# A change to a kernel

A Trainium2 kernel in raw Bass. Each change is traced through the code before it is run; then its result is given, and at the end why.

## The inputs

From the reference program:

~~~python
kernel_name = 'mk_flamingo_gated_d2_seqx_r4_02cdb5'
~~~

The reference program's inputs, by name, type and shape:

~~~text
x: float32 [16, 256, 256]
ctx_1024: float32 [16, 256, 256]
mask_B_ik0: int32 [16]
g_xattn: float32 [2]
g_ffn: float32 [2]
L0_xattn_Wq: float32 [256, 256]
L0_xattn_Wk: float32 [256, 256]
L0_xattn_Wv: float32 [256, 256]
L0_xattn_bv: float32 [256]
L0_xattn_Wo: float32 [256, 256]
L0_xattn_bo: float32 [256]
L0_ffn_gate_w: float32 [8, 256]
L0_ffn_up_w: float32 [8, 256, 256]
L0_ffn_up_b: float32 [8, 256]
L0_ffn_down_w: float32 [8, 256, 256]
L0_ffn_down_b: float32 [8, 256]
L0_ffn_sh_up_w: float32 [256, 256]
L0_ffn_sh_up_b: float32 [256]
L0_ffn_sh_down_w: float32 [256, 256]
L0_ffn_sh_down_b: float32 [256]
L1_xattn_W_q: float32 [256, 256]
L1_xattn_W_k: float32 [256, 256]
L1_xattn_W_v: float32 [256, 256]
L1_xattn_W_o: float32 [256, 256]
L1_ffn_Wp: float32 [256, 256]
L1_ffn_sim_matrix: float32 [8, 256]
L1_ffn_temperature: float32 []
L1_ffn_W1: float32 [8, 256, 1024]
L1_ffn_b1: float32 [8, 1024]
L1_ffn_W2: float32 [8, 1024, 256]
L1_ffn_b2: float32 [8, 256]
~~~

## The kernel

This version passes the check below. Parts that the changes do not touch are left out, as marked.

~~~python
from contextlib import ExitStack, nullcontext
import concourse.bass as bass
from concourse import mybir
P = 128
F32 = mybir.dt.float32
F32R = mybir.dt.float32r
BF16 = mybir.dt.bfloat16
I32 = mybir.dt.int32
U32 = mybir.dt.uint32
ALU = mybir.AluOpType
ACT = mybir.ActivationFunctionType
AX_X = mybir.AxisListType.X
# ... lines 13 to 15 left out
class Step:
    def __init__(self, pair, off, count):
        self.pair, self.off, self.count = pair, off, count
    def at(self, d):
        return self.pair * 2 + (self.off + d)
    def half(self, d):
        return self.pair + (self.off + d) // 2
    def par(self, d):
        return (self.off + d) % 2
    def has(self, d):
        return not isinstance(self.pair, int) or 0 <= self.at(d) < self.count
# ... lines 27 to 41 left out
def need(eng, sem, value, base=0):
    if isinstance(value, int) and value <= 0:
        return
    eng.wait_ge(sem, value + base)
# ... lines 46 to 50 left out
class Resident:
    def __init__(self, nc, ctx, tokens, width):
        def sb(name, shape, dt):
            return ctx.enter_context(nc.sbuf_tensor(name, shape, dt))
# ... lines 55 to 57 left out
        self.rows_sent = [[ctx.enter_context(nc.semaphore(f"rows_sent{layer}{n}")) for n in range(2)] for layer in range(2)]
# ... lines 59 to 61 left out
def clear_semaphores(nc, ctx_sems):
    with nc.Block() as block:
        @block.gpsimd
        def _(pool):
            for s in ctx_sems:
                pool.sem_clear(s)
def setup_phase(nc, keep, g_xattn, g_ffn):
    with ExitStack() as ctx:
# ... lines 70 to 74 left out
        def _(sp):
            for n, g in enumerate((g_xattn, g_ffn)):
                row = g.rearrange("(a n) -> a n", a=1)
                sp.dma_start(gates[:, 2 * n:2 * n + 2], row.to_broadcast((P, 2))).then_inc(gates_loaded, 16)
        @block.scalar
        def _(act):
# ... lines 81 to 83 left out
        def _(pool):
# ... lines 85 to 91 left out
TS = 256
# ... lines 93 to 102 left out
class Routed:
    def __init__(self, nc, ctx, layer, tokens, D, F):
        tag = f"t{layer}_"
        def sb(name, shape, dt=F32):
            return ctx.enter_context(nc.sbuf_tensor(tag + name, shape, dt))
# ... lines 108 to 115 left out
class ExpertWeights:
    def __init__(self, nc, ctx, layer, D, F):
        tag = f"t{layer}_"
        def sb(name, shape, dt=F32):
            return ctx.enter_context(nc.sbuf_tensor(tag + name, shape, dt))
        def sem(name):
            s = ctx.enter_context(nc.semaphore(tag + name))
            self.all_sems.append(s)
            return s
# ... lines 125 to 133 left out
    def load_first(self, eng, up_w, down_w, down_b):
# ... lines 135 to 137 left out
        eng.dma_start(self.down_bias[:], row.to_broadcast((P,) + tuple(down_b.shape))).then_inc(self.bias_loaded, 16)
def layer_phase(nc, keep, routed, layer, x_in, ctx_in, lens, weights, biases, F, up_b, gate, shared, load_experts, xs, x_acc):
    B, S, D = ctx_in.shape
    H, HD = 16, D // 16
    KC, TC = D // P, S // P
    causal = soft = layer == 0
    scale = HD ** -0.5
    PAIRS = ((0, 0), (1, 0), (2, 0), (0, 1), (1, 1), (0, 2))
    STACK = HD * len(PAIRS)
# ... lines 147 to 152 stand in the diff
    NP = 2 * GH
    PAD = VW - HD
    gate_col = layer
# ... lines 156 to 158 left out
    R = region_rows(tokens)
# ... lines 160 to 162 left out
    GW = E if soft else D + E
    J = tokens // TS
    all_sems = []
    with ExitStack() as ctx:
        def sb(name, shape, dt=F32):
            return ctx.enter_context(nc.sbuf_tensor(f"a{layer}_" + name, shape, dt))
        def pair(name, shape, dt=F32):
            return [sb(f"{name}{n}", shape, dt) for n in range(2)]
        def rsb(name, shape, dt=F32):
            return ctx.enter_context(nc.sbuf_tensor(f"r{layer}_" + name, shape, dt))
        def sem(name):
            s = ctx.enter_context(nc.semaphore(f"a{layer}_" + name))
            all_sems.append(s)
            return s
        def sems(name):
            return [sem(f"{name}{n}") for n in range(2)]
        def rsem(name):
            s = ctx.enter_context(nc.semaphore(f"r{layer}_" + name))
# ... lines 181 to 184 left out
        assert HH * HD == P
        ctx_rows = pair("ctx_rows", [P, TC, D])
        xn = pair("xn", [P, TC, D])
        xn_t = [pair(f"xn_t{n}_", [P, KC, S], F32R) for n in range(2)]
        ctx_t = [pair(f"ctx_t{n}_", [P, KC, S], F32R) for n in range(2)]
# ... lines 190 to 195 left out
        qk = sb("qk", [P, 2 * KC, S])
        rest = sb("rest", [P, 2 * KC, S])
        parts = pair("parts", [P, 2 * KC, 3, S], BF16)
        q_stack = pair("q_stack", [P, H, S], BF16)
        k_stack = pair("k_stack", [P, H, S], BF16)
# ... lines 201 to 209 stand in the diff
        den_recip = sb("den_recip", [P, KC, S])
        heads_t = pair("heads_t", [P, KC, S])
        if causal:
            mask_st = sb("mask_st", [P, 2, P], BF16)
            mask_ts = sb("mask_ts", [P, 2, P], BF16)
            bv_rows = sb("bv_rows", [P, KC, GH, 2, HD])
            bv_cols = sb("bv_cols", [P, KC, P])
            bo_rows = sb("bo_rows", [P, D])
        else:
            lens_i = sb("lens_i", [P, B], I32)
            lens_f = sb("lens_f", [P, B])
            iota_t = sb("iota_t", [P, S])
            neg_col = sb("neg_col", [P, 1])
            valid = sb("valid", [P, S])
            mask_row = pair("mask_row", [P, S], BF16)
# ... lines 225 to 297 left out
        stage = [ctx.enter_context(nc.psum_tensor(f"a{layer}_stage{n}", [P, 512], F32)) for n in range(2)]
# ... lines 299 to 310 left out
        bo_gated = sem("bo_gated")
# ... lines 312 to 332 left out
        k_done = sem("k_done")
        v_done = sem("v_done")
        q_ready = sem("q_ready")
        k_ready = sem("k_ready")
        v_ready = sem("v_ready")
        valid_done = sem("valid_done")
# ... lines 339 to 341 left out
        parts_ready = sem("parts_ready")
        stacked = [sems(f"stacked_half{n}_") for n in range(2)]
# ... lines 344 to 351 stand in the diff
        max_stacked = [sems(f"max_stacked_half{half}_") for half in range(2)]
        scores_t_done = sem("scores_t_done")
        probs_ready = sem("probs_ready")
        pv_done = sem("pv_done")
# ... lines 356 to 394 left out
        rows_sent = keep.rows_sent[layer]
        table_step = rsem("table_step")
        x_stored = rsem("x_stored")
        if soft:
# ... lines 399 to 407 left out
        N_CONSTS = 2 if causal else 1
        N_READY = 8
# ... lines 410 to 415 stand in the diff
        def stage_view(n):
            return stage[n % 2][:].rearrange("p (c h d) -> p c d h", c=KC * KC, d=HD) if n < 2 else stage[n % 2][:]
        def x_rows(b):
            at = b * TC
            return keep.x[:, at:at + TC, :] if isinstance(b, int) else keep.x[:, bass.ds(at, TC), :]
        block = ctx.enter_context(nc.Block())
        @block.sync
        def _(sp):
# ... lines 424 to 428 left out
            if causal:
                bv, bo = biases
                sp.dma_start(ctx_rows[1][:, 0], bv.rearrange("(a d) -> a d", a=1).to_broadcast((P, D))).then_inc(consts_loaded, 16)
                sp.dma_start(bo_rows[:], bo.rearrange("(a d) -> a d", a=1).to_broadcast((P, D))).then_inc(consts_loaded, 16)
            else:
                sp.dma_start(lens_i[:], lens.rearrange("(a n) -> a n", a=1).to_broadcast((P, B))).then_inc(consts_loaded, 16)
            sp.dma_start(up_b_rows[:], up_b.rearrange("e (c p) -> (e c) p", p=P)).then_inc(r_loaded, 16)
            if soft:
# ... lines 437 to 441 left out
                sp.dma_start(sh_down_bias[:], sh_down_b.rearrange("(a d) -> a d", a=1).to_broadcast((P, D))).then_inc(r_loaded, 16)
            else:
# ... lines 444 to 446 left out
                sp.dma_start(temp[:], temperature.rearrange("(a d) -> a d", a=1).to_broadcast((P, 1))).then_inc(r_loaded, 16)
            sp.wait_ge(consts_ready, N_READY)
            if causal:
                sp.wait_ge(bv_spread, 1)
            def store_x(i):
                b = i.at(-2) if soft else i.at(-1)
                sp.wait_ge(sh_added if soft else x_updated, b + 1)
                sp.dma_start(acc_tiles[b], x_rows(b)).then_inc(x_stored, 16)
            def step(i):
                if i.has(5):
                    need(sp, stats_done, i.at(3) + 1)
                    sp.dma_start(x_rows(i.at(5)), x_tiles[i.at(5)]).then_inc(x_loaded[i.par(5)], 16)
                if i.has(4):
                    need(sp, ctx_turned, i.at(2) + 1)
                    sp.dma_start(ctx_rows[i.par(4)][:], ctx_tiles[i.at(4)]).then_inc(ctx_loaded[i.par(4)], 16)
                if i.has(2):
                    p = i.par(2)
                    need(sp, parts_ready, i.at(2) + 1)
                    for half in range(2):
                        need(sp, scores_t_done, i.at(0) * H + HH * (half + 1))
                        hs = slice(half * HH, half * HH + HH)
                        at = 0
                        for q, k in PAIRS:
                            sp.dma_start(q_stack[p][at:at + HD, hs, :], parts[p][:, half, q, :]).then_inc(stacked[half][p], 16)
# ... lines 471 to 476 stand in the diff
                    store_x(i)
            pipeline(sp, step, B, FIRST, LAST, HEAD, TAIL)
# ... lines 479 to 486 left out
        def _(pool):
            for n in range(2):
                nc.gpsimd.memset(q_stack[n][STACK:P, :, :], 1.0).then_inc(ones_filled, 1)
# ... lines 490 to 492 left out
            if causal:
# ... lines 494 to 504 left out
            else:
                nc.gpsimd.iota(iota_t[:], pattern=[[1, S]], base=0, channel_multiplier=0,
                               allow_small_or_imprecise_dtypes=True).then_inc(consts_step, 1)
                nc.gpsimd.memset(neg_col[:], NEG_LO).then_inc(consts_step, 1)
                pool.wait_ge(consts_step, 3)
                nc.gpsimd.memset(neg_col[STACK:STACK + 1, :], NEG_HI).then_inc(consts_step, 1)
                pool.wait_ge(consts_step, 4)
            nc.gpsimd.memset(var_eps[:], 1.0).then_inc(consts_ready, 1)
            def rstd_of(b):
# ... lines 514 to 517 left out
                if causal:
                    pool.wait_ge(xn_ready, b + 1)
                    if isinstance(b, int) and b == 0:
                        pool.wait_ge(bo_gated, 1)
                    nc.gpsimd.tensor_tensor(x_rows(b), x_rows(b), bo_rows[:].unsqueeze(1).to_broadcast((P, TC, D)), ALU.add).then_inc(x_biased, 1)
# ... lines 523 to 537 left out
            nc.gpsimd.affine_select(out=before16[:], in_=before16[:], compare_op=ALU.is_gt, fill=0.0, base=0,
                                    pattern=[[1, P]], channel_multiplier=-1).then_inc(r_consts_step, 1)
            nc.gpsimd.iota(pad_rows[:, :, D + 1], pattern=[[P, TT]], base=tokens, channel_multiplier=1,
# ... lines 541 to 546 stand in the diff
                pool.wait_ge(sim_step, 2)
                nc.gpsimd.tensor_tensor(sim_rnorm[:], sim_ss_min[:], minus_half[0:E, 0:1], ALU.pow).then_inc(sim_step, 1)
            def route_rstd(i):
# ... lines 550 to 558 left out
            def bias_x(i):
                b = i.at(-1)
                pool.wait_ge(r_xn_ready, b + 1)
# ... lines 562 to 567 stand in the diff
                pool.wait_ge(rows_copied, b + 1)
                for k in range(2):
                    for c in range(TC):
                        pool.indirect_dma_start(out=xs, out_offset=bass.IndirectOffsetOnAxis(ap=slot[p][:, k, c:c + 1], axis=0),
                                                in_=rows[p][:, k, c, :], in_offset=None).then_inc(rows_sent[p], 16)
            def step(i):
                if i.has(2):
                    b, p = i.at(2), i.par(2)
                    pool.wait_ge(part_hi, b + 1)
                    nc.gpsimd.tensor_tensor(rest[:], qk[:], parts[p][:, :, 0, :], ALU.subtract).then_inc(part_rest, 1)
                if not soft and i.has(-2):
                    invert_norm(i)
                if i.has(2):
                    b, p = i.at(2), i.par(2)
                    pool.wait_ge(part_mid, b + 1)
                    nc.gpsimd.tensor_tensor(parts[p][:, :, 2, :], rest[:], parts[p][:, :, 1, :], ALU.subtract).then_inc(parts_ready, 1)
                if i.has(-1):
                    route_rstd(i)
                    if soft:
# ... lines 587 to 592 stand in the diff
            for n in range(2):
                pool.wait_ge(rows_sent[n], 16 * 2 * TC * B // 2)
        @block.vector
        def _(dve):
            for n in range(2):
                nc.vector.memset(v_pad[n][:], 0.0).then_inc(consts_ready, 1)
                nc.vector.memset(k_stack[n][STACK:P, :, :], 1.0).then_inc(consts_ready, 1)
            for at, value in ((0, 0.0), (PAD, 1.0), (PAD + HD, 0.0)):
                nc.vector.memset(ones_pad[:, at:at + HD], value).then_inc(consts_ready, 1)
            dve.wait_ge(consts_ready, N_READY)
            dve.wait_ge(consts_loaded, 16 * N_CONSTS)
            if causal:
                for m in range(KC):
                    src = ctx_rows[1][:, 0, m * P:(m + 1) * P].rearrange("p (half n d) -> p half n d", half=2, d=HD)
                    for half in range(2):
                        last = nc.vector.tensor_copy(bv_rows[:, m, :, half, :], src[:, half])
                last.then_inc(bv_spread, 1)
            else:
                nc.vector.tensor_copy(lens_f[:], lens_i[:]).then_inc(bo_gated, 1)
                dve.wait_ge(bo_gated, 1)
# ... lines 613 to 629 left out
            for c in range(KC):
                for m in range(KC):
                    src = w_rows[:, 3, c, m * P:(m + 1) * P].rearrange("p (half n d) -> p half n d", half=2, d=HD)
# ... lines 633 to 635 left out
            for n in range(3):
                dve.wait_ge(w_hi_done, n + 1)
                nc.vector.tensor_tensor(w_view(w_t[1], n), stage_view(n), w_view(w_t[0], n).bitcast(F32), ALU.subtract).then_inc(w_ready, 1)
# ... lines 639 to 642 left out
            if causal:
# ... lines 644 to 646 left out
                nc.vector.tensor_scalar(bo_rows[:], bo_rows[:], keep.tanh_gates[:, gate_col:gate_col + 1], None, ALU.mult).then_inc(bo_gated, 1)
            dve.wait_ge(r_consts_ready, 1)
            dve.wait_ge(r_loaded, 16 * N_LOADS)
            if soft:
                nc.vector.tensor_scalar(sh_down[:], sh_down[:], 0.5, None, ALU.mult)
                nc.vector.tensor_scalar(sh_down_bias[:], sh_down_bias[:], keep.tanh_gates[:, ffn_gate_col:ffn_gate_col + 1], None,
                                        ALU.mult).then_inc(prep_done, 1)
            else:
                dve.wait_ge(sim_step, 3)
                nc.vector.tensor_scalar(sim_unit[:], sim_rows[:], sim_rnorm[:, 0:1], None, ALU.mult).then_inc(sim_step, 1)
                nc.vector.reciprocal(temp_recip[:], temp[:]).then_inc(prep_done, 1)
                dve.wait_ge(prep_done, 1)
# ... lines 659 to 675 stand in the diff
                dve.wait_ge(pv_done, b * GROUPS + (m + 1) * 2)
                nc.vector.reciprocal(den_recip[:, m, cols], pv[m][:, S + part * P:S + part * P + P]).then_inc(recip_done, 1)
            def divide(i, d, m):
                b, p = i.at(d), i.par(d)
                need(dve, o_done, b - 1)
                dve.wait_ge(recip_done, (b * KC + m + 1) * TC)
                nc.vector.tensor_tensor(heads_t[p][:, m, :], pv[m][:, 0:S], den_recip[:, m, :], ALU.mult).then_inc(heads_t_ready, 1)
            def update_x(i):
                b = i.at(-1)
                dve.wait_ge(o_done, b + 1)
                if causal:
                    dve.wait_ge(x_biased, b + 1)
# ... lines 688 to 700 stand in the diff
                nc.vector.tensor_tensor(lo, bank[:], hi.bitcast(F32), ALU.subtract).then_inc(ready, 1)
            def row_maxima(i, h):
                dve.wait_ge(scores_done, i.at(1) * H + h + 1)
                bank = scores[h % 2]
                if causal:
                    nc.vector.reduce_max(row_max[:, 0, h:h + 1], bank[:, 0:P], AX_X)
                    nc.vector.reduce_max(row_max[:, 1, h:h + 1], bank[:, P:3 * P], AX_X).then_inc(maxed, 1)
                else:
                    nc.vector.reduce_max(row_max[:, :, h], bank[:].rearrange("p (c t) -> p c t", c=TC), AX_X).then_inc(maxed, 1)
            def split_max(i, half):
                b = i.at(1)
                n = 2 * b + half + 1
                hs = slice(half * HH, half * HH + HH)
                dve.wait_ge(maxed, b * H + HH * (half + 1))
# ... lines 715 to 727 stand in the diff
                for c in range(TC):
                    last = nc.vector.bn_stats(r_stats[:, c, :], keep.x[:, b * TC + c, :])
                last.then_inc(r_stats_done, 1)
# ... lines 731 to 735 left out
            def route_apply(i):
                b, p = i.at(-1), i.par(-1)
                dve.wait_ge(r_rstd_done, b + 1)
                need(dve, rows_sent[p], i.half(-1) * 16 * 2 * TC)
                for c in range(TC):
                    last = nc.vector.tensor_scalar(rows[p][:, 0, c, 0:D], keep.x[:, b * TC + c, :], r_mean_var[:, c, 0:1],
                                                   r_rstd[:, c:c + 1], ALU.subtract, ALU.mult)
# ... lines 743 to 752 left out
            def pick_top(i):
                wait_apart(dve, gate_copied if soft else scores_ready, i.at(-2) + 1, consts_ready, 1)
# ... lines 755 to 757 left out
            def pick_index(i):
# ... lines 759 to 763 left out
                nc.vector.tensor_tensor(below_top[:], top[:], top[:, :, 0:1].to_broadcast((P, TC, E)), ALU.subtract).then_inc(below_done, 1)
# ... lines 765 to 776 left out
            def sum_shares(i):
# ... lines 778 to 780 left out
                if soft:
# ... lines 782 to 785 left out
                    nc.vector.tensor_tensor(share[:], exps[:, :, 0:2], exp_recip[:].unsqueeze(2).to_broadcast((P, TC, 2)), ALU.mult).then_inc(share_step, 1)
                else:
                    nc.vector.tensor_tensor(share_sum[:], exps[:, :, 0], exps[:, :, 1], ALU.add).then_inc(share_step, 1)
            def weigh_rows(i):
# ... lines 790 to 802 left out
                nc.vector.tensor_copy(rows[p][:, :, :, D + 1], token_ids[:, bass.ds(b * TC, TC)].unsqueeze(1).to_broadcast((P, 2, TC))).then_inc(rows_ready, 1)
            def place_rows(i):
# ... lines 805 to 807 left out
                nc.vector.tensor_tensor(place[:], stage[1][:, 0:TC * E].rearrange("p (c e) -> p c e", c=TC),
                                        next_row[:].unsqueeze(1).to_broadcast((P, TC, E)), ALU.add).then_inc(placed, 1)
                dve.wait_ge(placed, b + 1)
                nc.vector.tensor_tensor(next_row[:], next_row[:], stage[1][:, TC * E:TC * E + E], ALU.add).then_inc(counted, 1)
                nc.vector.tensor_tensor(place_of[:].rearrange("p k c e -> p k (c e)"), one_hot[:].rearrange("p k c e -> p k (c e)"),
                                        place[:].rearrange("p c e -> p (c e)").unsqueeze(1).to_broadcast((P, 2, TC * E)), ALU.mult).then_inc(place_picked, 1)
# ... lines 814 to 819 left out
            def bend_hidden(i):
# ... lines 821 to 823 left out
                nc.vector.scalar_tensor_tensor(out=flat[0], in0=flat[1], scalar=1.0, in1=flat[0],
                                               op0=ALU.add, op1=ALU.mult).then_inc(sh_hidden_ready, 1)
            def add_shared(i):
# ... lines 827 to 830 left out
                nc.vector.scalar_tensor_tensor(out=at, in0=stage[1][:], scalar=keep.tanh_gates[:, ffn_gate_col:ffn_gate_col + 1],
                                               in1=at, op0=ALU.mult, op1=ALU.add).then_inc(sh_added, 1)
            def step(i):
# ... lines 834 to 837 left out
                if not causal and i.has(2):
                    evac_k(i)
                for h in range(H):
                    if h == 12 and i.has(4):
# ... lines 842 to 872 stand in the diff
                    if h == 10 and i.has(-1):
# ... lines 874 to 882 stand in the diff
                    if h == 12 and soft and i.has(-2):
                        bend_hidden(i)
# ... lines 885 to 888 left out
                    if h == 14 and i.has(4):
                        ln_apply(i.at(4), i.par(4))
# ... lines 891 to 900 stand in the diff
                steps[0] += 1
                ins.then_inc(table_step, 1)
                dve.wait_ge(table_step, steps[0])
            dve.wait_ge(counted, B)
            tail_step(nc.vector.tensor_tensor(pad_slot_f[:], next_row[:].unsqueeze(2).to_broadcast((P, E, TT)),
                                              pad_offset[:].unsqueeze(1).to_broadcast((P, E, TT)), ALU.add))
            nc.vector.tensor_copy(pad_slot[:], pad_slot_f[:])
            tail_step(nc.vector.tensor_tensor(count[:], next_row[:], region_start[:], ALU.subtract))
            tail_step(nc.vector.tensor_tensor(beyond[:], count[:].unsqueeze(2).to_broadcast((P, E, J)),
                                              full_steps[:].unsqueeze(1).to_broadcast((P, E, J)), ALU.is_gt))
# ... lines 911 to 915 left out
            tail_step(nc.vector.tensor_tensor(past[:], tile_iota[:].unsqueeze(2).to_broadcast((P, tiles, E)),
                                              ends[:].unsqueeze(1).to_broadcast((P, tiles, E)), ALU.is_ge))
            tail_step(nc.vector.reduce_sum(region[:], past[:], AX_X))
            tail_step(nc.vector.tensor_tensor(past_tiles[:], past[:], n_tiles[:].unsqueeze(1).to_broadcast((P, tiles, E)), ALU.mult))
            tail_step(nc.vector.reduce_sum(first_tile[:], past_tiles[:], AX_X))
            tail_step(nc.vector.tensor_tensor(in_region[:], tile_iota[:], first_tile[:], ALU.subtract))
            tail_step(nc.vector.tensor_scalar(row_f[:], region[:], float(R), None, ALU.mult))
# ... lines 923 to 933 left out
        def _(act):
            for n in range(3):
                act.wait_ge(w_turned, n + 1)
                nc.scalar.activation(w_view(w_t[0], n), stage_view(n), ACT.Copy).then_inc(w_hi_done, 1)
            act.wait_ge(w_turned, 4)
            nc.scalar.activation(wo_t[:].rearrange("p m d -> p (m d)"), stage[1][:], ACT.Copy).then_inc(wo_ready, 1)
# ... lines 940 to 942 left out
            if causal:
                act.wait_ge(bv_turned, 1)
                nc.scalar.activation(bv_cols[:].rearrange("p m c -> p (m c)"), stage[0][:, 0:KC * P], ACT.Copy).then_inc(bv_copied, 1)
            act.wait_ge(prep_turned, 1)
            nc.scalar.activation(routed.up_bias[:], stage[0][:, 0:E * FC], ACT.Copy).then_inc(prep_copied, 1)
            act.wait_ge(prep_turned, 2)
            if soft:
                nc.scalar.activation(gate_w[:], stage[1][:, 0:KC * E].rearrange("p (k e) -> p k e", k=KC), ACT.Copy).then_inc(prep_copied, 1)
                act.wait_ge(prep_turned, 3)
                nc.scalar.activation(sh_up_bias[:], stage[0][:, 0:KC], ACT.Copy)
                nc.scalar.activation(sh_half_bias[:], stage[0][:, 0:KC], ACT.Copy, scale=0.5).then_inc(prep_copied, 1)
                act.wait_ge(prep_copied, 3)
            else:
                nc.scalar.activation(gate_w[:, :, 0:D], stage[1][:].rearrange("p (k d) -> p k d", k=KC), ACT.Copy).then_inc(prep_copied, 1)
                act.wait_ge(prep_turned, 3)
                nc.scalar.activation(sim_t[:], stage[0][:, 0:KC * E].rearrange("p (k e) -> p k e", k=KC), ACT.Copy).then_inc(prep_copied, 1)
                act.wait_ge(prep_turned, 4)
                nc.scalar.activation(gate_w[:, :, D:D + E], stage[1][:, 0:KC * E].rearrange("p (k e) -> p k e", k=KC), ACT.Copy).then_inc(prep_copied, 1)
            def evac_q(i):
# ... lines 962 to 964 left out
                nc.scalar.activation(qk[:, 0:KC, :].rearrange("p c s -> p (c s)"), stage[0][:], ACT.Copy, scale=scale).then_inc(q_ready, 1)
            def evac_k(i):
                b = i.at(2)
                act.wait_ge(k_done, b + 1)
                nc.scalar.activation(qk[:, KC:2 * KC, :].rearrange("p c s -> p (c s)"), stage[0][:], ACT.Copy).then_inc(k_ready, 1)
            def evac_v(i):
                b, p = i.at(1), i.par(1)
                act.wait_ge(v_done, b + 1)
                need(act, pv_done, (b - 1) * GROUPS)
                nc.scalar.activation(v_pad[p][:, PAD:].rearrange("p (n w) -> p n w", w=VW)[:, :, 0:HD],
                                     stage[1][:].rearrange("p (n w) -> p n w", w=HD), ACT.Copy).then_inc(v_ready, 1)
            def cut_hi(i):
                b, p = i.at(2), i.par(2)
                act.wait_ge(q_ready, b + 1)
                act.wait_ge(k_ready, b + 1)
                for half in range(2):
                    need(act, stacked[half][p], i.half(2) * 16 * STACK_DMAS)
                nc.scalar.activation(parts[p][:, :, 0, :], qk[:], ACT.Copy).then_inc(part_hi, 1)
            def cut_mid(i):
                act.wait_ge(part_rest, i.at(2) + 1)
                nc.scalar.activation(parts[i.par(2)][:, :, 1, :], rest[:], ACT.Copy).then_inc(part_mid, 1)
# ... lines 986 to 998 stand in the diff
                need(act, q_done, b - 1)
                nc.scalar.activation(xn_t[p][0][:].rearrange("p c s -> p (c s)"), stage[0][:], ACT.Copy).then_inc(xn_hi_done, 1)
            def evac_ctx(i):
                b, p = i.at(3), i.par(3)
                act.wait_ge(ctx_turned, b + 1)
                need(act, v_done, b - 1)
                nc.scalar.activation(ctx_t[p][0][:].rearrange("p c s -> p (c s)"), stage[1][:], ACT.Copy).then_inc(ctx_hi_done, 1)
            def exponentials(i, h):
                b = i.at(0)
                width = 3 * P if causal else 4 * P
                act.wait_ge(scores_t_done, b * H + h + 1)
                if h % GH == 0:
                    need(act, pv_done, b * GROUPS + h // GH - 1)
                nc.scalar.activation(probs[h % NP][:, 0:width], scores_t[h % 2][:, 0:width], ACT.Exp).then_inc(probs_ready, 1)
            def evac_gate(i):
                b = i.at(-2)
                act.wait_ge(gate_done, b + 1)
                if soft:
                    need(act, index_done, b)
                    nc.scalar.activation(raw_scores[:], stage[1][:, 0:TC * E].rearrange("p (c e) -> p c e", c=TC), ACT.Copy).then_inc(gate_copied, 1)
                else:
# ... lines 1020 to 1023 left out
                    for c in range(TC):
                        last = nc.scalar.activation(raw_scores[:, c, :], stage[c][:, D:D + E], ACT.Copy)
# ... lines 1026 to 1039 left out
            def evac_route(i):
                b = i.at(-1)
                act.wait_ge(r_xn_turned, b + 1)
# ... lines 1043 to 1051 stand in the diff
                    evac_q(i)
                if i.has(0):
                    stack_max(i, 0, 1)
                if causal and i.has(2):
                    evac_k(i)
# ... lines 1057 to 1081 stand in the diff
            pipeline(act, step, B, FIRST, LAST, HEAD, TAIL)
        @block.tensor
        def _(pe):
# ... lines 1085 to 1102 left out
            if causal:
# ... lines 1104 to 1110 left out
            if soft:
# ... lines 1112 to 1120 left out
                pe.wait_ge(bo_gated, 1)
# ... lines 1122 to 1140 left out
            def turn(bank, src, done):
                for kc in range(KC):
                    for c in range(TC):
                        last = nc.tensor.transpose(bank[:, kc * S + c * P:kc * S + c * P + P], src(c, kc), keep.ident[:])
# ... lines 1145 to 1153 left out
            def project(bank, n, cols, done):
                for c in range(TC):
                    for kc in range(KC):
                        for w, x in TERMS:
                            last = nc.tensor.matmul(bank[:, c * D:(c + 1) * D], cols[x][:, kc, c * P:(c + 1) * P], w_t[w][:, n, kc, :],
                                                    start=(kc == 0 and (w, x) == TERMS[0]), stop=(kc == KC - 1 and (w, x) == TERMS[-1]))
# ... lines 1160 to 1166 stand in the diff
            def project_q(i):
                b, p = i.at(2), i.par(2)
                pe.wait_ge(xn_t_ready, b + 1)
                need(pe, max_t_ready, 2 * i.at(0) + 1)
                need(pe, r_xn_t_ready, i.upto(-2))
                project_t(stage[0], 0, xn_t[p], q_done)
            def turn_max_late(i):
                need(pe, ctx_t_ready, i.upto(2))
                if soft:
# ... lines 1176 to 1178 left out
                need(pe, v_ready, i.upto(0))
                need(pe, x_updated, i.at(-1))
                turn_max(i, 0, 1)
            def project_k(i):
                b, p = i.at(2), i.par(2)
                pe.wait_ge(ctx_t_ready, b + 1)
                pe.wait_ge(q_ready, b + 1)
                project_t(stage[0], 1, ctx_t[p], k_done)
# ... lines 1187 to 1266 left out
            def score_head(i, h):
                b, p = i.at(1), i.par(1)
                if h % HH == 0:
                    pe.wait_ge(stacked[h // HH][p], (i.half(1) + 1) * 16 * STACK_DMAS)
                need(pe, maxed, b * H + h - 1)
                bank, q, k = scores[h % 2], q_stack[p], k_stack[p]
                at = slice(0, STACK + MASK_ROWS)
                if causal:
# ... lines 1275 to 1280 left out
                    for c in range(TC):
                        last = nc.tensor.matmul(bank[:, c * S:(c + 1) * S], q[at, h, c * P:(c + 1) * P], k[at, h, :], start=True, stop=True)
                last.then_inc(scores_done, 1)
# ... lines 1284 to 1293 stand in the diff
                    nc.tensor.matmul(bank[:, P:2 * P], k[at, h, 0:P], q[at, h, P:S], start=True, stop=True)
                    nc.tensor.matmul(bank[:, 2 * P:3 * P], keep.ident16[:], mask_ts[:, 1, :], start=True, stop=False)
                    last = nc.tensor.matmul(bank[:, 2 * P:3 * P], k[at, h, P:S], q[at, h, P:S], start=False, stop=True)
# ... lines 1297 to 1300 left out
            def mix_group(i, d, g):
                b, p = i.at(d), i.par(d)
                pe.wait_ge(probs_ready, b * H + (g + 1) * GH)
                if g == 0:
                    pe.wait_ge(v_ready, b + 1)
# ... lines 1306 to 1308 left out
                own = PAD * (1 - half)
                for what in range(2):
                    for t in range(TC):
                        first, col = (t * P, t * S) if causal else (0, t * S)
                        for n in range(GH):
                            h = g * GH + n
                            at = own + (t * H + h) * VW
                            cols = v_pad[p][:, at:at + VW] if what == 0 else ones_pad[:, own:own + VW]
                            last = nc.tensor.matmul(bank[n * VW:(n + 1) * VW, what * S + first:what * S + S], cols,
                                                    probs[h % NP][:, col:col + S - first], start=(half == 0 and what == 0 and t == 0),
                                                    stop=(half == 1 and what == 1 and t == TC - 1), tile_position=(0, n * VW))
                last.then_inc(pv_done, 1)
            def step(i):
                if i.has(2):
                    project_q(i)
                if i.has(-1):
                    mix_group(i, -1, GROUPS - 1)
# ... lines 1326 to 1329 left out
                for h in range(H):
                    if i.has(1):
                        score_head(i, h)
                    if i.has(0):
# ... lines 1334 to 1352 stand in the diff
                    if h == 13 and i.has(-1):
                        turn_route(i)
                    if h == 15 and soft and i.has(-2):
# ... lines 1356 to 1358 left out
def expert_phase(nc, keep, routed, held, layer, F, act_func, up_w, down_w, down_b, xs, x_acc):
# ... lines 1360 to 1362 left out
    KC, FC = D // P, F // P
    tiles = tile_count(tokens)
    tag = f"e{layer}_"
# ... lines 1366 to 1369 left out
    with ExitStack() as ctx:
        def sb(name, shape, dt=F32):
            return ctx.enter_context(nc.sbuf_tensor(tag + name, shape, dt))
        def sem(name):
            s = ctx.enter_context(nc.semaphore(tag + name))
            all_sems.append(s)
            return s
# ... lines 1377 to 1390 left out
        def bank(name):
            return ctx.enter_context(nc.psum_tensor(tag + name, [P, 512], F32))
        turned = bank("turned")
# ... lines 1394 to 1434 left out
        def cut_weights_lo(eng, ops, e, n):
            eng.wait_ge(w_hi_done, e + 1)
            ops.tensor_tensor(up_lo[n][:], up[n][:], up_hi[n][:].bitcast(F32), ALU.subtract).then_inc(w_cut[n], 1)
            ops.tensor_tensor(down_lo[n][:], down[n][:], down_hi[n][:].bitcast(F32), ALU.subtract).then_inc(w_cut[n], 1)
# ... lines 1439 to 1443 left out
        def _(sp):
            def load_rows(t, n):
# ... lines 1446 to 1451 left out
                sp.dma_start(xs_rows[n][:], xs[bass.ds(row, TS), :].rearrange("(c p) w -> p c w", p=P)).then_inc(xs_loaded[n], 16)
# ... lines 1453 to 1470 left out
        def _(pool):
# ... lines 1472 to 1496 left out
        def _(dve):
            def turn_out(t, n):
                dve.wait_ge(xs_turned, t + 1)
                src = turned[:, 0:KC * TS]
                if split:
                    hi, lo = (parts[n][:].rearrange("p k s -> p (k s)") for parts in (xs_hi, xs_lo))
                    nc.vector.tensor_copy(hi, src).then_inc(xs_hi_done, 1)
                    dve.wait_ge(xs_hi_done, t + 1)
                    nc.vector.tensor_tensor(lo, src, hi.bitcast(F32), ALU.subtract).then_inc(xs_t_ready, 1)
                else:
                    nc.vector.tensor_copy(xs_t[n][:].rearrange("p k s -> p (k s)"), src).then_inc(xs_t_ready, 1)
            def cut_hidden(t):
                for g in range(N_BANKS):
                    hi, lo = (x[:, g * PER_BANK:(g + 1) * PER_BANK, :].rearrange("p k s -> p (k s)") for x in (hidden_hi, hidden_lo))
                    dve.wait_ge(hidden_hi_done, N_BANKS * t + g + 1)
                    nc.vector.tensor_tensor(lo, h_bank[g][:], hi.bitcast(F32), ALU.subtract).then_inc(hidden_cut, 1)
# ... lines 1513 to 1519 left out
            def step(i):
# ... lines 1521 to 1531 left out
                nc.vector.tensor_tensor(y_biased[p][:], y_bank[:].rearrange("p (c d) -> p c d", c=TT),
                                        down_bias[:, bass.ds(e, 1), :].to_broadcast((P, TT, D)), ALU.add).then_inc(bias_added, 1)
# ... lines 1534 to 1543 left out
        def _(act):
            def round_hidden(t, g):
# ... lines 1546 to 1548 left out
                nc.scalar.activation(hidden_hi[:, g * PER_BANK:(g + 1) * PER_BANK, :].rearrange("p k s -> p (k s)"),
                                     h_bank[g][:], ACT.Copy).then_inc(hidden_hi_done, 1)
            def step(i):
                t = i.at(0)
                e = expert_of(act, t)
                for fc in range(FC):
# ... lines 1555 to 1558 left out
                    nc.scalar.activation(out, h_bank[g][:, at:at + TS], act_func,
                                         bias=routed.up_bias[:, bass.ds(e * FC + fc, 1)]).then_inc(hidden_ready, 1)
# ... lines 1561 to 1565 left out
        def _(pe):
# ... lines 1567 to 1614 left out
def gated_flamingo(nc, p, out):
    x, ctx_in, lens = p["x"], p["ctx_1024"], p["mask_B_ik0"]
    B, S, D = x.shape
# ... lines 1618 to 1647 left out
def kernel(**inputs):
# ... lines 1649 to 1658 left out
    B, S, D = inputs["x"].shape
# ... lines 1660 to 1663 left out
~~~

## The check

Each version is built for the chip and then run in the instruction-level simulator with its race detector on. The run must end, and the outputs must be finite and agree with the reference within bounds. A version can fail by a data race, a semaphore race, a deadlock, NaN or inf, wrong values, a read of memory that it has not written, or a refusal by the build. The simulator fills memory that was never written with NaN and refuses most reads of bytes that still belong to an earlier tile.

## Change 1, to the kernel above

~~~diff
--- before.py
+++ after.py
@@ -147,6 +147,7 @@
     MASK_ROWS = 0 if causal else 2
     MAX_ROW = STACK + MASK_ROWS
     HH = H // 2
+    MP = 2
     VW = 2 * HD
     GH = P // VW
     GROUPS = H // GH
@@ -201,9 +202,8 @@
         v_pad = pair("v_pad", [P, PAD + TC * H * VW])
         ones_pad = sb("ones_pad", [P, PAD + HD + PAD])
         row_max = sb("row_max", [P, TC, H])
-        max_rest = sb("max_rest", [P, TC, H])
-        max_parts = sb("max_parts", [P, TC, 2, 3, HH], BF16)
-        max_t = [pair(f"max_t{half}_", [3 * HH, S], BF16) for half in range(2)]
+        max_parts = sb("max_parts", [P, TC, 2, MP, HH], BF16)
+        max_t = [pair(f"max_t{half}_", [MP * HH, S], BF16) for half in range(2)]
         probs = [sb(f"probs{n}", [P, 512]) for n in range(NP - 4)] + [w_rows[:, n].rearrange("p c d -> p (c d)") for n in range(4)]
         wo_rows = probs[0][:].rearrange("p (o m n half d) -> p o m n half d", o=KC, m=KC, n=GH, half=2)
         wo_t = sb("wo_t", [P, KC, D])
@@ -344,8 +344,6 @@
         scores_done = sem("scores_done")
         maxed = sem("maxed")
         max_hi = sem("max_hi")
-        max_r1 = sem("max_r1")
-        max_mid = sem("max_mid")
         max_ready = sem("max_ready")
         max_turned = sem("max_turned")
         max_t_ready = sem("max_t_ready")
@@ -410,6 +408,7 @@
         N_LOADS = 6 if soft else 4
         SHARES = 5 if soft else 2
         STACK_DMAS = 2 * len(PAIRS) + (0 if causal else 1)
+        GATE_AT, O_AT, V_AT, RANK_AT, CTX_AT = (1, 4, 6, 9, 12) if soft else (2, 5, 8, 10, 13)
         FIRST, LAST, HEAD, TAIL = -3, B + 1, B + 5, 0
         def w_view(w, n):
             return w[:, n].rearrange("p c (o d h) -> p (c o) d h", o=KC, d=HD) if n < 2 else w[:, n].rearrange("p c d -> p (c d)")
@@ -471,6 +470,7 @@
                             sp.dma_start(k_stack[p][at:at + HD, hs, :], parts[p][:, KC + half, k, :]).then_inc(stacked[half][p], 16)
                             at += HD
                         if not causal:
+                            need(sp, valid_done, 2 * i.at(2) + 2)
                             row = mask_row[p][STACK:STACK + 2, :].unsqueeze(1).to_broadcast((2, HH, S))
                             sp.dma_start(k_stack[p][STACK:STACK + 2, hs, :], row).then_inc(stacked[half][p], 16)
                 if i.has(-2 if soft else -1):
@@ -541,6 +541,8 @@
                            allow_small_or_imprecise_dtypes=True).then_inc(r_consts_step, 1)
             pool.wait_ge(r_consts_step, 6)
             nc.gpsimd.memset(r_rstd[:], 1.0).then_inc(r_consts_ready, 1)
+            if not causal:
+                pool.wait_ge(bo_gated, 1)
             if not soft:
                 pool.wait_ge(sim_step, 1)
                 nc.gpsimd.tensor_scalar(sim_ss_min[:], sim_ss[:], 1e-24, None, ALU.max).then_inc(sim_step, 1)
@@ -562,6 +564,16 @@
                 if isinstance(b, int) and b == 0:
                     pool.wait_ge(prep_done, 1)
                 nc.gpsimd.tensor_tensor(x_rows(b), x_rows(b), sh_down_bias[:].unsqueeze(1).to_broadcast((P, TC, D)), ALU.add).then_inc(sh_x_biased, 1)
+            def mark_valid(i):
+                b, p = i.at(3), i.par(3)
+                n = slice(b, b + 1)
+                need(pool, k_ready, b)
+                nc.gpsimd.tensor_scalar(valid[:], iota_t[:], lens_f[:, n], None, ALU.is_lt).then_inc(valid_done, 1)
+                need(pool, stacked[1][p], i.half(3) * 16 * STACK_DMAS)
+                need(pool, valid_done, 2 * b + 1)
+                nc.gpsimd.tensor_scalar(mask_row[p][STACK:STACK + 2, :], iota_t[STACK:STACK + 2, :], lens_f[STACK:STACK + 2, n],
+                                        neg_col[STACK:STACK + 2, :], ALU.is_ge, ALU.mult).then_inc(valid_done, 1)
+                need(pool, valid_done, 2 * b + 2)
             def send_rows(i):
                 b, p = i.at(-2), i.par(-2)
                 wait_apart(pool, rows_ready, b + 1, consts_ready, 1)
@@ -587,6 +599,8 @@
                         bias_x(i)
                 if i.has(4):
                     rstd_of(i.at(4))
+                if not causal and i.has(3):
+                    mark_valid(i)
                 if i.has(-2):
                     send_rows(i)
             pipeline(pool, step, B, FIRST, LAST, HEAD, TAIL)
@@ -659,17 +673,10 @@
             def evac_k(i):
                 b, p = i.at(2), i.par(2)
                 need(dve, part_rest, b)
-                if not causal:
-                    n = bass.ds(b, 1)
-                    nc.vector.tensor_scalar(valid[:], iota_t[:], lens_f[:, n], None, ALU.is_lt).then_inc(valid_done, 1)
-                    if i.has(0):
-                        dve.wait_ge(stacked[1][p], i.half(2) * 16 * STACK_DMAS)
-                    nc.vector.tensor_scalar(mask_row[p][STACK:STACK + 2, :], iota_t[STACK:STACK + 2, :], lens_f[STACK:STACK + 2, n],
-                                            neg_col[STACK:STACK + 2, :], ALU.is_ge, ALU.mult).then_inc(valid_done, 1)
-                    dve.wait_ge(valid_done, 2 * b + 2)
-                    dve.wait_ge(k_done, b + 1)
-                    nc.vector.tensor_tensor(qk[:, KC:2 * KC, :], stage[0][:].rearrange("p (c s) -> p c s", c=KC),
-                                            valid[:].unsqueeze(1).to_broadcast((P, KC, S)), ALU.mult).then_inc(k_ready, 1)
+                dve.wait_ge(valid_done, 2 * b + 2)
+                dve.wait_ge(k_done, b + 1)
+                nc.vector.tensor_tensor(qk[:, KC:2 * KC, :], stage[0][:].rearrange("p (c s) -> p c s", c=KC),
+                                        valid[:].unsqueeze(1).to_broadcast((P, KC, S)), ALU.mult).then_inc(k_ready, 1)
             def invert_dens(i, d, m, part):
                 b = i.at(d)
                 cols = slice(part * P, part * P + P)
@@ -688,13 +695,6 @@
                 at = x_rows(b).rearrange("p c d -> p (c d)")
                 nc.vector.scalar_tensor_tensor(out=at, in0=stage[1][:], scalar=keep.tanh_gates[:, gate_col:gate_col + 1],
                                                in1=at, op0=ALU.mult, op1=ALU.add).then_inc(x_updated, 1)
-            def evac_v(i):
-                b, p = i.at(1), i.par(1)
-                dve.wait_ge(v_done, b + 1)
-                need(dve, pv_done, (b - 1) * GROUPS)
-                out = v_pad[p][:, PAD:].rearrange("p (n w) -> p n w", w=VW)[:, :, 0:HD]
-                src = stage[1][:].rearrange("p (n w) -> p n w", w=HD)
-                nc.vector.tensor_copy(out, src).then_inc(v_ready, 1)
             def turned_lo(i, out, bank, hi_done, ready):
                 hi, lo = (x[:].rearrange("p c s -> p (c s)") for x in out[i.par(3)])
                 dve.wait_ge(hi_done, i.at(3) + 1)
@@ -715,13 +715,8 @@
                 need(dve, max_turned, n - 2)
                 nc.vector.tensor_scalar(max_parts[:, :, half, 0, :], row_max[:, :, hs], -1.0, None, ALU.mult).then_inc(max_hi, 1)
                 dve.wait_ge(max_hi, n)
-                nc.vector.scalar_tensor_tensor(out=max_rest[:, :, hs], in0=row_max[:, :, hs], scalar=-1.0, in1=max_parts[:, :, half, 0, :],
-                                               op0=ALU.mult, op1=ALU.subtract).then_inc(max_r1, 1)
-                dve.wait_ge(max_r1, n)
-                nc.vector.tensor_copy(max_parts[:, :, half, 1, :], max_rest[:, :, hs]).then_inc(max_mid, 1)
-                dve.wait_ge(max_mid, n)
-                nc.vector.tensor_tensor(max_parts[:, :, half, 2, :], max_rest[:, :, hs], max_parts[:, :, half, 1, :],
-                                        ALU.subtract).then_inc(max_ready, 1)
+                nc.vector.scalar_tensor_tensor(out=max_parts[:, :, half, 1, :], in0=row_max[:, :, hs], scalar=-1.0,
+                                               in1=max_parts[:, :, half, 0, :], op0=ALU.mult, op1=ALU.subtract).then_inc(max_ready, 1)
             def route_stats(i):
                 b = i.at(-1)
                 wait_apart(dve, x_updated, b + 1, consts_ready, 1)
@@ -842,31 +837,29 @@
                         dve.wait_ge(stats_done, i.at(4) + 1)
                     if i.has(1):
                         row_maxima(i, h)
-                    if h == 2 and not soft and i.has(-2):
+                    if h == GATE_AT + 1 and not soft and i.has(-2):
                         floor_ss(i)
-                    if h == 3 and i.has(-2):
+                    if h == GATE_AT + 2 and i.has(-2):
                         if not soft:
                             scale_scores(i)
                         pick_top(i)
-                    if h == 4 and i.has(-2):
+                    if h == GATE_AT + 3 and i.has(-2):
                         pick_index(i)
-                    if h == 5 and i.has(-2):
+                    if h == GATE_AT + 4 and i.has(-2):
                         index_to_float(i)
-                    if h == 5 and i.has(-1):
+                    if h == O_AT + 1 and i.has(-1):
                         update_x(i)
-                    if h == 6 and i.has(-2):
+                    if h == GATE_AT + 4 and i.has(-2):
                         mark_chosen(i)
-                    if h == 6 and i.has(-1):
+                    if h == O_AT + 2 and i.has(-1):
                         route_stats(i)
-                    if h == 7 and not causal and i.has(1):
-                        evac_v(i)
-                    if h == 7 and i.has(-1):
+                    if h == O_AT + 3 and i.has(-1):
                         route_mean(i)
                     if h == 8 and i.has(1):
                         split_max(i, 0)
                     if h == 9 and i.has(3):
                         turned_lo(i, xn_t, stage[0], xn_hi_done, xn_t_ready)
-                    if h == 10 and i.has(-2):
+                    if h == RANK_AT + 1 and i.has(-2):
                         place_rows(i)
                     if h == 10 and i.has(-2):
                         sum_shares(i)
@@ -874,9 +867,9 @@
                         route_apply(i)
                     if h == 11 and i.has(4):
                         ln_stats(i.at(4), i.half(4), i.par(4))
-                    if h == 11 and i.has(-2):
+                    if h == RANK_AT + 2 and i.has(-2):
                         sum_slots(i)
-                    if h == 13 and i.has(3):
+                    if h == CTX_AT + 1 and i.has(3):
                         turned_lo(i, ctx_t, stage[1], ctx_hi_done, ctx_t_ready)
                     if h == 12 and i.has(4):
                         ln_mean(i.at(4))
@@ -891,10 +884,10 @@
                     if h == 15 and i.has(0):
                         invert_dens(i, 0, 0, 1)
                         divide(i, 0, 0)
+                if i.has(1):
+                    split_max(i, 1)
                 if soft and i.has(-2):
                     add_shared(i)
-                if i.has(1):
-                    split_max(i, 1)
             pipeline(dve, step, B, FIRST, LAST, HEAD, TAIL)
             steps = [0]
             def tail_step(ins):
@@ -986,13 +979,11 @@
             def stack_max(i, d, half):
                 b, p = i.at(d), i.par(d)
                 act.wait_ge(max_turned, 2 * b + half + 1)
-                need(act, max_stacked[half][p], i.half(d) * 48)
+                need(act, max_stacked[half][p], i.half(d) * 16)
                 turned = max_t[half][p]
-                nc.scalar.activation(turned[:], stage[half][0:3 * HH, 0:S // 2].bitcast(BF16), ACT.Copy).then_inc(max_t_ready, 1)
+                nc.scalar.activation(turned[:], stage[half][0:MP * HH, 0:S // 2].bitcast(BF16), ACT.Copy).then_inc(max_t_ready, 1)
                 act.wait_ge(max_t_ready, 2 * b + half + 1)
-                for j in range(3):
-                    act.dma_start(q_stack[p][MAX_ROW + j:MAX_ROW + j + 1, half * HH:half * HH + HH, :],
-                                  turned[j * HH:(j + 1) * HH, :]).then_inc(max_stacked[half][p], 16)
+                act.dma_start(q_stack[p][MAX_ROW:MAX_ROW + MP, half * HH:half * HH + HH, :], turned[:]).then_inc(max_stacked[half][p], 16)
             def evac_xn(i):
                 b, p = i.at(3), i.par(3)
                 act.wait_ge(xn_turned, b + 1)
@@ -1043,9 +1034,9 @@
                 need(act, sh_up_done if soft else gate_done, b)
                 nc.scalar.activation(r_xn_t[:].rearrange("p k s -> p (k s)"), stage[0][:], ACT.Copy).then_inc(r_xn_t_ready, 1)
             def copy_rows(i):
-                b, p = i.at(-1), i.par(-1)
+                b, p = i.at(-2), i.par(-2)
                 act.wait_ge(r_xn_ready, b + 1)
-                need(act, rows_sent[p], i.half(-1) * 16 * 2 * TC)
+                need(act, rows_sent[p], i.half(-2) * 16 * 2 * TC)
                 nc.scalar.activation(rows[p][:, 1, :, 0:D], rows[p][:, 0, :, 0:D], ACT.Copy).then_inc(rows_copied, 1)
             def step(i):
                 if i.has(2):
@@ -1057,25 +1048,25 @@
                 for h in range(H):
                     if i.has(0):
                         exponentials(i, h)
-                    if h == 7 and causal and i.has(1):
+                    if h == V_AT + 1 and i.has(1):
                         evac_v(i)
                     if h == 1 and i.has(2):
                         cut_hi(i)
-                    if h == 1 and i.has(-2):
+                    if h == GATE_AT and i.has(-2):
                         evac_gate(i)
                     if h == 3 and soft and i.has(-2):
                         bend_up(i)
                     if h == 5 and i.has(2):
                         cut_mid(i)
-                    if h == 6 and i.has(-2):
+                    if h == GATE_AT + 5 and i.has(-2):
                         route_exps(i)
                     if h == 8 and i.has(3):
                         evac_xn(i)
-                    if h == 12 and i.has(3):
+                    if h == CTX_AT and i.has(3):
                         evac_ctx(i)
                     if h == 13 and i.has(1):
                         stack_max(i, 1, 0)
-                    if h == 13 and i.has(-1):
+                    if h == 10 and i.has(-2):
                         copy_rows(i)
                     if h == 14 and i.has(-1):
                         evac_route(i)
@@ -1160,7 +1151,7 @@
                 last.then_inc(done, 1)
             def turn_max(i, d, half):
                 wait_apart(pe, max_ready, 2 * i.at(d) + half + 1, consts_ready, N_READY)
-                turned = stage[half][0:3 * HH, 0:S // 2].bitcast(BF16)
+                turned = stage[half][0:MP * HH, 0:S // 2].bitcast(BF16)
                 for c in range(TC):
                     last = nc.tensor.transpose(turned[:, c * P:(c + 1) * P], max_parts[:, c, half].rearrange("p j h -> p (j h)"), keep.ident16[:])
                 last.then_inc(max_turned, 1)
@@ -1284,10 +1275,10 @@
             def score_head_t(i, h):
                 b, p = i.at(0), i.par(0)
                 if h % HH == 0:
-                    pe.wait_ge(max_stacked[h // HH][p], (i.half(0) + 1) * 48)
+                    pe.wait_ge(max_stacked[h // HH][p], (i.half(0) + 1) * 16)
                 need(pe, probs_ready, b * H + h - 1)
                 bank, q, k = scores_t[h % 2], q_stack[p], k_stack[p]
-                at = slice(0, MAX_ROW + 3)
+                at = slice(0, MAX_ROW + MP)
                 if causal:
                     nc.tensor.matmul(bank[:, 0:P], keep.ident16[:], mask_ts[:, 0, :], start=True, stop=False)
                     nc.tensor.matmul(bank[:, 0:P], k[at, h, 0:P], q[at, h, 0:P], start=False, stop=True)
@@ -1334,19 +1325,19 @@
                         score_head_t(i, h)
                         if h % GH == 1 and h > GH:
                             mix_group(i, 0, h // GH - 1)
-                    if h == 1 and i.has(-2):
+                    if h == GATE_AT and i.has(-2):
                         gate_rows_of(i)
                     if h == 2 and soft and i.has(-2):
                         shared_up(i)
-                    if h == 4 and i.has(-1):
+                    if h == O_AT and i.has(-1):
                         project_heads(i)
-                    if h == 6 and i.has(1):
+                    if h == V_AT and i.has(1):
                         project_v(i)
                     if h == 8 and i.has(3):
                         turn_xn(i)
-                    if h == 9 and i.has(-2):
+                    if h == RANK_AT and i.has(-2):
                         rank(i)
-                    if h == 12 and i.has(3):
+                    if h == CTX_AT and i.has(3):
                         turn_ctx(i)
                     if h == 12 and i.has(1):
                         turn_max_early(i)
~~~

### Trace

1. Hunks in order.
 - `MP = 2`.
 - `max_rest` dropped; `max_parts` is [P, TC, 2, 2, HH] and `max_t` is [16, S].
 - Semaphores `max_r1` and `max_mid` dropped.
 - Per-layer positions (1,4,6,9,12) for soft, (2,5,8,10,13) otherwise.
 - SP gains a `valid_done` wait before the mask DMA.
 - Pool waits `bo_gated`, and gains `mark_valid` (writes `valid`, `mask_row`) with its call.
 - DVE `evac_k` loses the mask work, and DVE `evac_v` goes.
 - `split_max` shrinks to two parts.
 - DVE step positions change; `split_max(i, 1)` goes before `add_shared`.
 - ACT `stack_max` uses one DMA of 16; `copy_rows` moves to `at(-2)`, h 10; `evac_v` runs for both layers.
 - PE `turn_max`, `score_head_t` and positions follow.

2. Two-part maximum. HD = 16 and D = 256 follow from TC, KC and the 512-wide stage views; H = 16, HH = 8, STACK = 96. `split_max` writes -max as bf16, waits `max_hi` at n = 2b+half+1, then writes -max - hi into part 1 and increments `max_ready`. The same-engine read-after-write has its semaphore, which the Trainium skill asks for on VectorE. One increment of `max_hi` per call keeps n exact. Is precision lost? The residue is about 2^-17 of the maximum, but numerator and `ones_pad` denominator both come from the same `probs`, so a per-query shift cancels. No wrong value follows.

3. Transpose and DMA shapes. `max_parts[:, c, half]` gives 2*8 = 16 columns, so the transpose fills 16 partitions of `turned`, and `max_t` is [16, 256]. The destination `q_stack[p][MAX_ROW:MAX_ROW + MP, 8 heads, :]` is (2, 8, 256) against a source of (16, 256). Is that legal? Source partition j*8+h matches row j, head h in flat order, 4096 elements each. The printed stacking DMA already pairs (16, 8, 256) with `parts[p][:, half, q, :]`, (128, 256), so the builder takes this form. The destination steps partitions only in dim 0.

4. Counts. Each (half, p) now receives 16 per batch; `score_head_t` waits `(i.half(0) + 1) * 16` and `stack_max` waits `i.half(d) * 16`. For b=2: 16 before reuse of `max_t`, 32 before use. The contraction runs to MAX_ROW+2: 98 for layer 0, 100 for layer 1. `k_stack` rows from 96 were filled with 1.0; in layer 1 rows 96 and 97 take the mask and 98, 99 stay 1.0. Consistent.

5. `mark_valid` coverage and indices. FIRST = -3 and LAST = B+1 make B+5 steps, equal to HEAD, so b is read as a Python int and `slice(b, b + 1)` as an ordinary slice; `pipeline` itself is left out. At step -3 b = 0, and every b up to B-1 is met. Inputs: `lens_f` comes from DVE with `bo_gated`, which pool waits; `iota_t` and `neg_col` are Pool's own, behind `consts_step` 3 and 4. The `bo_gated` wait sits after Pool's `var_eps` increment, and DVE's `consts_ready` total is 2+2+3+1 = 8, so the startup has no cycle. Operands are SBUF on Pool, starting at partition 96.

6. `valid` is one buffer. `need(pool, k_ready, b)` waits for `evac_k(b-1)`, its last reader; `evac_k(b)` waits `valid_done` 2b+2. For b=1: k_ready 1, then valid_done 3, 4. Pool is the only incrementer, so no mixed increments can meet the wait. Closed by the `k_ready` line.

7. `mask_row[p]` is read by the DMAs of both halves, yet Pool waits only `stacked[1][p]`, at (b//2)*16*13. DMA completion is not FIFO per issuing engine, as the Trainium skill's DMA page says, so is the half-0 read of batch b-2 unordered? For b≥3, Pool has already waited `part_mid` of b-1 in this step. ACT issues `cut_mid` at h 5, after `exponentials(i, 5)` of batch b-3, which needs `scores_t_done`. PE ran `score_head` of batch b-2, h 0, before that, and it waits `stacked[0][p]`. The TensorE page has matmuls completing in program order, so the chain holds. For b=2 no `at(0)` exists; there `rstd_of(i.at(4))` precedes `mark_valid`, and its input comes from DVE `ln_mean` at h 12, after `row_maxima` h 0 of batch 0, which waited `scores_done`. The wait inside `rstd_of` is left out, but its operand is that mean. No race shows.

8. Deadlock through Pool. Pool step t runs `mark_valid(t+3)`, needing `evac_k(t+2)` at the head of DVE step t, which needs `mark_valid(t+2)` from Pool step t-1. The `stacked[1]` count needs batch t+1, issued in SP step t-1 after PE step t-1's scores. SP's new wait at step t is for batch t+2, also marked in step t-1. Every edge points back.

9. `evac_v` on ACT in layer 1: PE `project_v` at h 8, ACT at h 9. ACT's `evac_xn` at h 8 needs `turn_xn`, issued by PE right after `project_v` into the other bank, so ACT is not stuck. `pv_done` at (b-1)*4 was met by `mix_group(i, -1, 3)` at this step's start. `v_pad`'s memsets precede DVE's `w_ready`, which orders them through PE. The `v_ready` increment remains one per batch.

10. Bank order in layer 1. `stage[1]`: max late, gate (2), heads (5), v (8), rank (10), ctx (13), the old sequence. Evacuations: ACT gate 2, DVE `update_x` 6, ACT v 9, DVE `place_rows` 11, ACT ctx 13, DVE lo 14; each follows its producer. Rank at PE h 10 can wait for v: ACT h 9 needs `scores_t` head 9 and `project_v` of h 8, both already issued, and the `pv_done` count already met. `stage[0]`: at h 13 `turn_ctx` precedes `turn_route`, and ACT does `evac_ctx` before `stack_max(i, 1, 0)`, so no cycle. The waits guarding `rank` and `turn_ctx` are left out, but the order they guard is kept.

11. DVE moves. `mark_chosen` comes after `index_to_float` with `update_x` between, and ACT `route_exps` is at GATE_AT+5, before `sum_shares` at 10. In layer 1 `sum_shares` now precedes `place_rows`; the printed operands (`exps`, `share` against `stage[1]`, `next_row`) do not meet. `split_max(i, 1)` before `add_shared` needs `max_turned` n-2, issued by PE early in the same step; nothing in `add_shared` feeds it.

12. `copy_rows` at `at(-2)`. It needs `r_xn_ready` from the previous step, and Pool's `send_rows` of the same batch waits `rows_copied`. The next write to `rows[p]` is `route_apply(b+2)`, behind `rows_sent[p]`. It may now run beside `weigh_rows` of the same buffer; the printed writer there touches column D+1 while the copy touches 0:D, so bytes differ. Lines 790 to 802 are left out.

13. Weighing. Nothing printed fails. The riskiest new access is Pool's write of `mask_row[p]`; `pool.wait_ge(part_mid, b + 1)` closes it, with `rstd_of` for b=2. Left-out waits in `rank`, `turn_ctx` and `weigh_rows` keep some doubt. The forecast is a pass.

Verdict before the run: it passes the check (chance of passing: 82 in 100).

### Result

The version failed with a data race.

~~~text
RaceCondition: Serialization hazard (Pool instruction with Q7 core 6 reading SBUF partitions 96-111 then Pool instruction with Q7 core 0 reading SBUF partitions 96-111): the earlier instruction completes at semaphore $103 >= 320 and engine Pool has only waited for $103 >= 256 when the current instruction issues; two Q7 cores both reading, or both writing, the same 16 SBUF partitions at the same time can corrupt data and hang the Pool engine (seen on trn2 hardware). Make the Pool engine wait for the earlier instruction's completion before it issues the current one.
Earlier instruction:
I-13488 :  PL DMACopy out=[dt.float32@routed_rows_dram_set:[[258, 35584], [1, 258]]] in=[dt.float32@r1_rows1_set+774:[[1032, 128], [1, 258]], dt.uint32@r1_slot1_set+3:[[4, 128], [1, 1]], R[Pool_last_index_13486]] queue=qPoolDynamic mode=Copy oob_is_err=True cce_op=AluOpType.bypass single_packet=False ant_dge_precooked=False  update:S[rows_sent11]+=16
Current instruction:
I-13503 :  PL TensorScalarPtr wait:S[a1_valid_done]>=31 out=[dt.bfloat16@a1_mask_row1_set+24576:[[256, 2], [1, 256]]] in=[dt.float32@a1_iota_t_set+24576:[[256, 2], [1, 256]], dt.float32@a1_lens_f_set+1551:[[16, 2], [1, 1]], dt.float32@a1_neg_col_set+96:[[1, 2], [1, 1]]] op0=AluOpType.is_ge reverse0=False op1=AluOpType.mult reverse1=False apply_transpose=False is_tensor_scalar_addr=False is_scalar_tensor_tensor=False is_tensor_tensor_scan=False negate_second_output=False  update:S[a1_valid_done]++1
~~~

## Trying a fix

The earlier line is the last indirect DMA of `send_rows(9)`, issued in step 11; its Q7 core 6 reads `slot` on partitions 96-111 and it completes at `rows_sent11` 5 * 64 = 320. The current line is the `mask_row` write for batch 15 in step 12: lens offset 1551 = 96 * 16 + 15. The added `mark_valid` starts it at partition 96, so core 0 reads the same partitions. Pool has waited only for 256. In earlier steps `rstd_of(i.at(4))` likely gave the order through DVE: `ln_mean` at h 12 follows `route_apply`, which waits for that count. Batch 16 does not exist, so step 12 lacks this. A wait of `i.half(-1) * 16 * 2 * TC` on `rows_sent[p]`, placed in `mark_valid`, supplies it without relying on `rstd_of`. Other printed partition-96 Pool writes precede the sends.

~~~diff
--- before.py
+++ after.py
@@ -571,4 +571,5 @@
                 nc.gpsimd.tensor_scalar(valid[:], iota_t[:], lens_f[:, n], None, ALU.is_lt).then_inc(valid_done, 1)
                 need(pool, stacked[1][p], i.half(3) * 16 * STACK_DMAS)
+                need(pool, rows_sent[p], i.half(-1) * 16 * 2 * TC)
                 need(pool, valid_done, 2 * b + 1)
                 nc.gpsimd.tensor_scalar(mask_row[p][STACK:STACK + 2, :], iota_t[STACK:STACK + 2, :], lens_f[STACK:STACK + 2, n],
~~~

Batches t+3 and t-3 share parity. In step 12 the wait is 5 * 64 = 320, the completion named; step 3 gives 64, and earlier steps give nothing. The counted DMAs were issued in the previous step, so no cycle arises, and the next increments of that semaphore follow the wait in Pool order. The other parity is older and ordered by step 11. What remains is a fault in the tail steps, left-out waits, or the two-part maximum's values. Chance of passing: 86 in 100.

The patched version passed the check.

The passing run confirms that the added wait on `rows_sent[p]` cures the reported overlap; the patched version was not run on a chip. In step 12 Pool can no longer write `mask_row` for batch 15 beside batch 9's sends. The new line does not count batch t-4's sends, but printed lines order them without `rstd_of`: `need(pool, k_ready, b)` waits in step 12 for 15, which `evac_k(14)` gives at the head of DVE's step 12, after `route_apply(10)` of step 11 has waited for 5 * 64 on the other parity's `rows_sent`. The account of how batch t-3's sends were ordered in earlier steps rests on left-out lines. No other printed place needs mending.

## Why change 1 failed

The message's rule decides: two Q7 cores may not read the same 16 SBUF partitions at once, and cores count from the operand's start partition. In the passing kernel DVE did this work, so no Pool instruction started at partition 96 while sends were in flight. By the message, such an overlap can corrupt data and hang the Pool engine, and this was seen on trn2. This kernel on a chip: not run.

The trace in hindsight. Step 5 went wrong. It closed with "Operands are SBUF on Pool, starting at partition 96", which treats the start as a legality matter and never asks which core reads those partitions or which Pool instruction is still in flight. Step 6 looked only at `valid`, step 7 only at DMA reads of `mask_row`, and step 12 visited `send_rows` without setting it beside the next step's `mark_valid`.

The printed code showed the pair. `send_rows` is the last call in Pool's `step`, the printed Pool lines wait for `rows_sent` only after the pipeline, and `mark_valid` follows one step later. The added waits for `2 * b + 1` and `2 * b + 2` separate the instruction from its Pool neighbours within the step, but not from the previous step's DMA. The patched version adds that wait.

Step 7 leaned on `rstd_of(i.at(4))` for b=2 but did not ask what happens once `i.has(4)` is false while `i.has(3)` still holds. That is the case in pipeline step 12, where the run failed. The GPSIMD page of the Trainium skill warns that consecutive Pool instructions are no barrier between cores, though its map is printed for start 0.

The counts in steps 4, 6 and 7 recompute correctly. The conclusion of step 13, "Nothing printed fails", falls with step 5.

To carry over. When work moves to Pool with operands that start above partition 0, work out which Q7 core touches which 16 partitions, and check that Pool has waited, directly or through another engine, or drained, for the completion of every earlier Pool instruction, indirect DMAs included, in which a different core reads them where the new one reads, or writes them where it writes. Bytes that one core writes and another reads need the wait of any dependency. Check later Pool instructions against the new one in the same way. Check the last steps of the pipeline too, where waits of stages that have run out are gone.
